# A change to a kernel

A Trainium2 kernel in raw Bass. Each change is traced through the code before it is run; then its result is given, and at the end why.

## The inputs

From the reference program:

~~~python
kernel_name = 'mk_flamingo_gated_d2_seqx_r4_1937d4'
~~~

The reference program's inputs, by name, type and shape:

~~~text
x: float32 [16, 256, 256]
ctx_1024: float32 [16, 77, 256]
mask_1x1xSxS2_fk0: float32 [1, 1, 256, 77]
mask_BxS2_bf0: bool [16, 77]
g_xattn: float32 [2]
g_ffn: float32 [2]
L0_xattn_Wq: float32 [256, 256]
L0_xattn_bq: float32 [256]
L0_xattn_Wk: float32 [256, 256]
L0_xattn_bk: float32 [256]
L0_xattn_Wv: float32 [256, 256]
L0_xattn_bv: float32 [256]
L0_xattn_Wp: float32 [256, 256]
L0_xattn_bp: float32 [256]
L0_ffn_gate_w: float32 [8, 256]
L0_ffn_w1: float32 [8, 256, 256]
L0_ffn_b1: float32 [8, 256]
L0_ffn_w2: float32 [8, 256, 256]
L0_ffn_b2: float32 [8, 256]
L0_ffn_w3: float32 [8, 256, 256]
L0_ffn_b3: float32 [8, 256]
L0_ffn_sw1: float32 [256, 256]
L0_ffn_sb1: float32 [256]
L0_ffn_sw2: float32 [256, 256]
L0_ffn_sb2: float32 [256]
L0_ffn_sw3: float32 [256, 256]
L0_ffn_sb3: float32 [256]
L1_xattn_Wq: float32 [256, 256]
L1_xattn_bq: float32 [256]
L1_xattn_Wk: float32 [256, 256]
L1_xattn_bk: float32 [256]
L1_xattn_Wv: float32 [256, 256]
L1_xattn_bv: float32 [256]
L1_xattn_Wo: float32 [256, 256]
L1_xattn_bo: float32 [256]
L1_xattn_ln1_g: float32 [256]
L1_xattn_ln1_b: float32 [256]
L1_xattn_W1: float32 [256, 1024]
L1_xattn_b1: float32 [1024]
L1_xattn_W2: float32 [1024, 256]
L1_xattn_b2: float32 [256]
L1_xattn_ln2_g: float32 [256]
L1_xattn_ln2_b: float32 [256]
L1_ffn_ln1_g: float32 [256]
L1_ffn_ln1_b: float32 [256]
L1_ffn_w1: float32 [1024, 256]
L1_ffn_b1: float32 [1024]
L1_ffn_ln2_g: float32 [1024]
L1_ffn_ln2_b: float32 [1024]
L1_ffn_w2: float32 [256, 1024]
L1_ffn_b2: float32 [256]
~~~

## The kernel

This version passes the check below. Parts that the changes do not touch are left out, as marked.

~~~python
import numpy as np
from contextlib import ExitStack
import concourse.bass as bass
from concourse import mybir
from concourse.alu_op_type import AluOpType as ALU
F32 = mybir.dt.float32
F32R = mybir.dt.float32r
U8 = mybir.dt.uint8
U32 = mybir.dt.uint32
I32 = mybir.dt.int32
ACT = mybir.ActivationFunctionType
AX = mybir.AxisListType
P = 128
BATCH, SEQ, DIM = 16, 256, 256
CTX = 77
CTXP = CTX + 1
HEADS, HD = 16, 16
EXPERTS = 8
KC = DIM // P
TILES = BATCH * SEQ // P
BT = SEQ // P
# ... lines 22 to 26 left out
MT = 4
MB = TILES // MT
MN = MT * P
HID = 1024
HC = HID // P
EPS = 1e-5
MASKED = -1e30
MATRIX = KC * DIM
# ... lines 35 to 58 left out
    first = chunk * P // CTXP
# ... lines 60 to 70 left out
def after(engine, semaphore, value):
    if not (isinstance(value, int) and value <= 0):
        engine.wait_ge(semaphore, value)
class Block:
    def __init__(self, n, parity, half, base=0):
        self.n, self.z, self.half, self.base = n, parity, half, base
        self.count = n + base
    def next(self):
        return Block(self.n + 1, 1 - self.z, self.half + self.z, self.base)
    def last(self):
        return Block(self.n - 1, 1 - self.z, self.half - (1 - self.z), self.base)
def paired_blocks(engine, count, body, base=0, reach=1):
# ... lines 83 to 129 left out
def flamingo_kernel(nc, d, out, stages=4):
# ... lines 131 to 135 left out
    with root:
        def sb(scope, name, shape, dt=F32):
            return scope.enter_context(nc.sbuf_tensor("s_" + name, shape, dt))
        def sem(name):
            return root.enter_context(nc.semaphore(name))
# ... lines 141 to 149 left out
        gates = sb(root, "gates", [P, 4])
# ... lines 151 to 162 left out
        class AttentionSignals:
# ... lines 164 to 167 left out
            small_in = sem("a_small_in")
            bias_round = sem("a_bias_round")
            bias_split = sem("a_bias_split")
# ... lines 171 to 178 left out
            bn_done = sem("a_bn_done")
            ln_stats = sem("a_ln_stats")
            ln_eps = sem("a_ln_eps")
            ln_rstd = sem("a_ln_rstd")
            ln_done = sem("a_ln_done")
# ... lines 184 to 206 left out
            o_split = sem("a_o_split")
            y_ps = sem("a_y_ps")
            y_done = sem("a_y_done")
            mixed = sem("a_mixed")
# ... lines 211 to 222 stand in the diff
                self.bias_raw = sb(scope, n + "bias_raw", [1, DIM])
                self.bias_hi = sb(scope, n + "bias_hi", [1, DIM], F32R)
                self.bias_lo = sb(scope, n + "bias_lo", [1, DIM], F32R)
                self.bq, self.bk = COL_BQ[stage], COL_BK[stage]
# ... lines 227 to 231 left out
                self.x_hi = sb(scope, n + "x_hi", [P, KC, SEQ], F32R)
                self.x_lo = sb(scope, n + "x_lo", [P, KC, SEQ], F32R)
# ... lines 234 to 253 left out
                if stage == 0:
                    self.mask_raw = sb(scope, n + "mask_raw", [P, BT, CTXP])
                    self.mask = sb(scope, n + "mask", [P, BT, CTXP], F32R)
# ... lines 257 to 263 stand in the diff
                    self.mask = sb(scope, n + "mask", [1, BATCH, CTXP], F32R)
                self.scores = PSUM[:, 0:4, :].rearrange("p (b c) n -> p b c n", b=2)
                self.prob_t_ps = PSUM[:, 4:6, :].rearrange("p c (h n) -> p (c h) n", n=P)[:, 0:PC]
                self.o_ps = PSUM[:, 6, 0:HPC * VW].rearrange("p (h n) -> p h n", n=VW)
                self.o_t_bank = PSUM[:, 6, :]
# ... lines 269 to 275 stand in the diff
                    if s == 1:
# ... lines 277 to 283 stand in the diff
                dve.wait_ge(a.mixed, 2 * b.n + 2)
            def ln_stats(b):
                if a.stage == 0:
                    dve.wait_ge(a.x_in[b.z], 16 * (b.half + 1))
                for t in range(BT):
                    last = dve.bn_stats(a.stats[:, t, :], x[:, bass.ds(BT * b.n + t, 1), :])
                last.then_inc(a.bn_done, 1)
            def ln_aggregate(b):
                if isinstance(b.n, int):
                    dve.wait_ge(a.bn_done, b.count + 1)
                for t in range(BT):
                    last = dve.bn_aggr(a.mv[:, t, :], a.stats[:, t, :])
                last.then_inc(a.ln_stats, 1)
            def ln_apply(b):
                dve.wait_ge(a.ln_rstd, b.count + 1)
# ... lines 299 to 304 left out
                last.then_inc(a.ln_done, 1)
            def x_residue(b):
                dve.wait_ge(a.x_round, b.count + 1)
                dve.tensor_tensor(a.x_lo[:].rearrange("p k n -> p (k n)"), a.misc,
                                  a.x_hi[:].bitcast(F32).rearrange("p k n -> p (k n)"),
                                  ALU.subtract).then_inc(a.x_split, 1)
# ... lines 311 to 317 left out
            def keys_values(b):
# ... lines 319 to 323 left out
                dve.tensor_tensor(a.v[b.z][:, :, 0:HD],
                                  a.misc[0:CTXP, DIM:2 * DIM].rearrange("p (h n) -> p h n", n=HD),
                                  a.bv[:].rearrange("p (h n) -> p h n", n=HD),
                                  ALU.add).then_inc(a.kv_done, 1)
# ... lines 328 to 352 left out
            def residual(b):
# ... lines 354 to 358 left out
                else:
                    kept = z_kept[:, bass.ds(BT * b.n, BT), :]
                    dve.wait_ge(a.ln_kept, b.n + 1)
                    dve.tensor_tensor(kept, y, kept, ALU.add).then_inc(a.y_done, 1)
            dve.wait_ge(consts_done, 1)
            dve.wait_ge(gates_done, 1)
            dve.wait_ge(a.small_in, 32 * (a.stage + 1))
# ... lines 366 to 374 left out
            def body(b, behind, ahead):
# ... lines 376 to 390 left out
                if ahead:
                    x_residue(b.next())
# ... lines 393 to 398 left out
                score_max(b, 3)
                normalise(b, 1)
                if behind:
# ... lines 402 to 407 stand in the diff
            residual(final)
        def attention_on_scalar(act, a):
            def x_rounded(b):
                act.wait_ge(a.xt_ps, b.count + 1)
                after(act, a.q_ps, b.count)
                act.activation(a.x_hi[:].rearrange("p k n -> p (k n)"), a.misc, ACT.Copy).then_inc(a.x_round, 1)
            def q_rounded(b):
                act.wait_ge(a.q_ps, b.count + 1)
                for m in range(KC):
                    last = act.activation(a.q_hi[b.z][:, m, :], a.misc[:, m * SEQ:(m + 1) * SEQ], ACT.Identity,
                                          bias=cols[:, a.bq + m:a.bq + m + 1])
                last.then_inc(a.q_round, 1)
            def exponential(b, j):
                act.wait_ge(a.scores_read, UNITS * b.count + j + 1)
                act.activation(a.prob[j % 2], a.prob[j % 2], ACT.Exp,
                               scale=HD ** -0.5).then_inc(a.exp_done, 1)
            def transposed(b, j):
# ... lines 425 to 427 left out
                act.activation(a.prob_t[j % 2][:], a.prob_t_ps, ACT.Copy).then_inc(a.pt_done, 1)
            def o_rounded(b):
                act.wait_ge(a.ot_ps, b.count + 1)
                act.activation(a.o_hi[:].rearrange("p k n -> p (k n)"), a.o_t_bank, ACT.Copy).then_inc(a.o_round, 1)
# ... lines 432 to 591 left out
        def attention_on_gpsimd(pool, a, z_kept, side_job):
            def split_context(b):
# ... lines 594 to 597 left out
                pool.tensor_tensor(a.ctx_lo[b.z][:], a.ctx[b.z][:], a.ctx_hi[b.z][:].bitcast(F32),
                                   ALU.subtract).then_inc(a.ctx_split, 1)
            def inverse_std(b):
                pool.wait_ge(a.ln_stats, b.count + 1)
                after(pool, a.ln_done, b.count)
                pool.tensor_tensor(a.var_eps[:], a.mv[:, :, 1], eps_tile[:, 0:BT], ALU.add).then_inc(a.ln_eps, 1)
                pool.wait_ge(a.ln_eps, b.count + 1)
                pool.tensor_tensor(a.rstd[:], a.var_eps[:], neghalf[:, 0:BT], ALU.pow).then_inc(a.ln_rstd, 1)
            def keep_query(b):
                pool.wait_ge(a.ln_done, b.count + 1)
                pool.tensor_tensor(z_kept[:, bass.ds(BT * b.n, BT), :], a.xn[:], one([P, BT, DIM]),
                                   ALU.mult).then_inc(a.ln_kept, 1)
            def diagonal_keys(b):
# ... lines 611 to 613 left out
                pool.tensor_tensor(a.k_rest[:], a.k[:], a.k_round[:].bitcast(F32),
                                   ALU.subtract).then_inc(a.k_residue, 1)
                pool.wait_ge(a.k_residue, b.count + 1)
                hm = headmask[:].unsqueeze(2).broadcast_to([P, HPC, CTXP])
                for part, kd in ((a.k, a.kd_hi), (a.k_rest, a.kd_lo)):
                    for m in range(KC):
                        last = pool.tensor_tensor(kd[b.z][:, m], part[:, m, :].unsqueeze(1).broadcast_to([P, HPC, CTXP]),
# ... lines 621 to 646 stand in the diff
            def body(b, behind, ahead):
                if ahead > 1 and a.stage == 1:
                    slots_of(b.next().next())
                if ahead:
                    inverse_std(b.next())
                if ahead > 1 and a.stage == 1:
                    fetch(b.next().next())
                if ahead:
                    diagonal_keys(b.next())
                    if a.stage == 1:
# ... lines 657 to 661 left out
        class TokenSignals:
            bn_done = sem("t_bn_done")
            ln_stats = sem("t_ln_stats")
            ln_rstd = sem("t_ln_rstd")
            ln_done = sem("t_ln_done")
# ... lines 667 to 669 left out
        class Mixture(TokenSignals):
            def __init__(self, scope):
# ... lines 672 to 771 left out
        def mixture_on_sync(sp, m):
# ... lines 773 to 783 left out
            sorted_x, sorted_y = (d[n].rearrange("(t p) c -> p t c", p=P) for n in ("sorted_x", "sorted_y"))
# ... lines 785 to 903 left out
        def mixture_on_vector(dve, m):
            def ln_stats(b):
# ... lines 906 to 912 left out
            def ln_apply(b):
                dve.wait_ge(m.ln_rstd, 2 * (b.n + 1))
                for t in range(MT):
                    xt = x[:, bass.ds(MT * b.n + t, 1), :].rearrange("p o c -> p (o c)")
# ... lines 917 to 1008 left out
            rows = 2 * EXPERTS
# ... lines 1010 to 1024 left out
            def add(b):
# ... lines 1026 to 1043 left out
            def x_residue(g, j):
                dve.wait_ge(m.t_round, SHARED + GROUP * g.n + j + 1)
                dve.tensor_tensor(m.x_lo[j % 2][:, :, 0:P], m.xt_bank[:, :, 0:P], m.x_hi[j % 2][:, :, 0:P].bitcast(F32),
                                  ALU.subtract).then_inc(m.t_split, 1)
# ... lines 1048 to 1064 left out
        def mixture_on_tensor(pe, m):
# ... lines 1066 to 1160 left out
            def down(g, j, w):
# ... lines 1162 to 1164 left out
                pe.wait_ge(m.y_done, SHARED + n)
# ... lines 1166 to 1168 left out
            pe.wait_ge(m.bias_split, 1)
# ... lines 1170 to 1182 left out
            for j in (GROUP - 2, GROUP - 1):
                down(final_group, j, weights(final_group, j))
        class ParameterSignals(TokenSignals):
            small_in = sem("p_small_in")
# ... lines 1187 to 1215 stand in the diff
                self.base = BATCH
                self.const_done = sem("f_const_done")
                self.y_sum = sem("f_y_sum")
                self.bn2_done = sem("f_bn2_done")
                self.agg2_done = sem("f_agg2_done")
                self.ln2_stats = sem("f_ln2_stats")
                self.agg1_done = sem("f_agg1_done")
                self.ln2_rstd = sem("f_ln2_rstd")
                self.out_scaled = sem("f_out_scaled")
                self.out_ready = sem("f_out_ready")
                self.x_done = sem("f_x_done")
                self.x1_scaled = sem("f_x1_scaled")
                self.up_done = sem("f_up_done")
                self.gelu_done = sem("f_gelu_done")
# ... lines 1230 to 1249 stand in the diff
                    act.wait_ge(f.up_done, at + 1)
                    after(act, f.h_split, at - 3)
                    act.activation(f.h[m % 4][:], f.up_ps[:, m % 4], ACT.Gelu,
                                   bias=cols[:, COL_FB1 + m:COL_FB1 + m + 1]).then_inc(f.gelu_done, 1)
                    act.wait_ge(f.gelu_done, at + 1)
                    act.activation(f.h_hi[m % 4][:], f.h[m % 4][:], ACT.Copy).then_inc(f.h_round, 1)
                    if m == HC - 1 and ahead:
                        x_rounded(b.next())
                if not ahead:
# ... lines 1259 to 1265 stand in the diff
            def norm_2(b):
                pool.wait_ge(f.ln2_stats, b.n + 1)
                pool.tensor_tensor(f.rstd2[:], f.var2[:], neghalf[:, 0:MT], ALU.pow).then_inc(f.ln2_rstd, 1)
            norm_1(Block(0, 0, 0, f.base))
            def body(b, behind, ahead):
                for m in range(HC):
                    at = HC * b.n + m
# ... lines 1273 to 1275 left out
                        norm_1(b.next())
                    pool.wait_ge(f.h_round, at + 1)
                    pool.tensor_tensor(f.h_lo[m % 4][:], f.h[m % 4][:], f.h_hi[m % 4][:].bitcast(F32),
                                       ALU.subtract).then_inc(f.h_split, 1)
# ... lines 1280 to 1310 stand in the diff
                                  ALU.subtract).then_inc(f.x_split, 1)
            def sums(b):
                dve.wait_ge(f.y_ps, b.n + 1)
                if isinstance(b.n, int):
# ... lines 1315 to 1317 left out
                dve.tensor_tensor(f.y[:].rearrange("p t c -> p (t c)"), f.y_ps_bank.rearrange("p b n -> p (b n)"),
                                  f.x1[b.z][:].rearrange("p t c -> p (t c)"), ALU.add).then_inc(f.y_sum, 1)
                dve.wait_ge(f.y_sum, b.n + 1)
                for t in range(MT):
                    last = dve.bn_stats(f.stats2[:, t, :], f.y[:, t])
                last.then_inc(f.bn2_done, 1)
            def aggregate_2(b, covered):
                if not covered:
                    dve.wait_ge(f.bn2_done, b.n + 1)
                for t in range(MT):
                    last = dve.bn_aggr(f.mv2[:, t, :], f.stats2[:, t, :])
                last.then_inc(f.agg2_done, 1)
                dve.wait_ge(f.agg2_done, b.n + 1)
                dve.tensor_scalar(f.var2[:], f.mv2[:, :, 1], EPS, None, ALU.add).then_inc(f.ln2_stats, 1)
            def apply_2(b):
                for t in range(MT):
                    last = dve.scalar_tensor_tensor(f.y[:, t], f.y[:, t], f.mv2[:, t, 0:1], f.out_g[:], ALU.subtract, ALU.mult)
# ... lines 1335 to 1337 left out
                for t in range(MT):
                    last = dve.scalar_tensor_tensor(f.y[:, t], f.y[:, t], f.rstd2[:, t:t + 1], f.out_b[:], ALU.mult, ALU.add)
                last.then_inc(f.out_ready, 1)
            def residual(b):
# ... lines 1342 to 1368 stand in the diff
                if not behind:
                    ternary_weights_on_vector(dve, w)
                if ahead:
                    x_residue(b.next())
# ... lines 1373 to 1376 left out
            sums(final)
# ... lines 1378 to 1380 left out
        def ffn_on_tensor(pe, f):
            w1 = [both[:, 0:KC * HID].rearrange("p (k n) -> p k n", k=KC) for both in (ffn_hi, ffn_lo)]
            w2 = [both[:, KC * HID:].rearrange("p (k n) -> p k n", k=HC) for both in (ffn_hi, ffn_lo)]
            def transpose_x(b):
                pe.wait_ge(f.ln_done, b.count + 1)
# ... lines 1386 to 1390 left out
            def up(b, m):
# ... lines 1392 to 1394 left out
                product(pe, f.up_ps[:, m % 4], [(w1[0][:, k, part], w1[1][:, k, part], f.x_hi[b.z][:, k], f.x_lo[b.z][:, k])
                                                for k in range(KC)]).then_inc(f.up_done, 1)
            def down(b, m):
                if m == 0:
                    after(pe, f.y_sum, b.n)
                    for half in range(2):
                        for n, part in enumerate((f.bias_hi, f.bias_lo)):
# ... lines 1402 to 1404 left out
                pe.wait_ge(f.h_split, HC * b.n + m + 1)
                for t in range(MT):
                    part = slice(t * P, (t + 1) * P)
                    last = product(pe, f.y_ps_bank[:, t // 2, t % 2 * DIM:(t % 2 + 1) * DIM],
                                   [(f.h_hi[m % 4][:, part], f.h_lo[m % 4][:, part], w2[0][:, m], w2[1][:, m])],
                                   start=False, stop=m == HC - 1)
# ... lines 1411 to 1426 stand in the diff
                down(b, HC - 2)
                down(b, HC - 1)
            paired_blocks(pe, MB, body, f.base)
        class Ternary(ParameterSignals):
            def __init__(self, scope):
                self.raw = sb(scope, "t_raw", [P, 2, TER_COLS])
                self.code = sb(scope, "t_code", [P, 2, TER_COLS], F32R)
                self.rows_hi = sb(scope, "t_rows_hi", [P, 2, HC, P], F32R)
                self.rows_lo = sb(scope, "t_rows_lo", [P, 2, HC, P], F32R)
                self.sums = sb(scope, "t_sums", [P, 2])
                self.size = sb(scope, "t_size", [P, 2])
                self.scale = sb(scope, "t_scale", [P, 2])
                self.gate = sb(scope, "t_gate", [P, 1])
                self.neg_gate = sb(scope, "t_neg_gate", [P, 1])
                self.base = BATCH + MB
                self.raw_in = sem("r_raw_in")
                self.sums_done = sem("r_sums_done")
                self.total_ps = sem("r_total_ps")
                self.size_done = sem("r_size_done")
                self.code_done = sem("r_code_done")
                self.scale_done = sem("r_scale_done")
                self.bias_scaled = sem("r_bias_scaled")
                self.rows_round = sem("r_rows_round")
                self.rows_split = sem("r_rows_split")
                self.rows_ps = sem("r_rows_ps")
                self.rows_done = sem("r_rows_done")
                self.agg1_done = sem("r_agg1_done")
                self.xk_ps = sem("r_xk_ps")
                self.x_affine = sem("r_x_affine")
                self.up_done = sem("r_up_done")
                self.gelu_done = sem("r_gelu_done")
                self.gh_done = sem("r_gh_done")
                self.bn2_done = sem("r_bn2_done")
                self.agg2_done = sem("r_agg2_done")
                self.norm_step = sem("r_norm_step")
                self.rg_done = sem("r_rg_done")
                self.ht_ps = sem("r_ht_ps")
                self.h_round = sem("r_h_round")
                self.h_split = sem("r_h_split")
                self.y_ps = sem("r_y_ps")
                self.centred = sem("r_centred")
                self.x_shift = sem("r_x_shift")
                self.x_done = sem("r_x_done")
            def work_buffers(self, work):
                two, four = range(2), range(4)
# ... lines 1472 to 1502 left out
        def ternary_weights_on_tensor(pe, w):
            pe.wait_ge(w.sums_done, 1)
            pe.matmul(w.total, ones[:], w.sums[:], start=True, stop=True).then_inc(w.total_ps, 1)
# ... lines 1506 to 1536 left out
        def ternary_on_scalar(act, w):
# ... lines 1538 to 1543 left out
            def x_affine(b, k):
# ... lines 1545 to 1547 left out
                act.activation(w.xa[:, k], w.xt_bank, ACT.Identity, scale=cols[:, COL_G1 + k:COL_G1 + k + 1],
                               bias=cols[:, COL_T1 + k:COL_T1 + k + 1]).then_inc(w.x_affine, 1)
# ... lines 1550 to 1552 left out
            def gelu(b, t):
# ... lines 1554 to 1557 left out
                act.activation(w.h[t % 2][:], w.up_ps[:, t % 2].rearrange("p b n -> p (b n)"), ACT.Gelu,
                               scale=w.size[:, 0:1]).then_inc(w.gelu_done, 1)
            def rounded(b, t):
# ... lines 1561 to 1563 left out
                act.activation(w.h_hi[t % 2][:], w.ht_bank.rearrange("p b (k n) -> p (b k) n", n=P),
                               ACT.Copy).then_inc(w.h_round, 1)
# ... lines 1566 to 1583 left out
        def ternary_on_gpsimd(pool, w):
            pool.wait_ge(f.x_done, MB)
            def inverse_std(b):
                pool.wait_ge(w.ln_stats, b.count + 1)
                pool.tensor_tensor(w.rstd1[:], w.var1[:], neghalf[:, 0:MT], ALU.pow).then_inc(w.ln_rstd, 1)
# ... lines 1589 to 1593 left out
            def norm_2(b, t):
                at = MT * b.n + t
                pool.wait_ge(w.agg2_done, at + 1)
                pool.tensor_tensor(w.var2[t][:], w.mv2[t][:, 1:2], eps_tile[:, 0:1], ALU.add).then_inc(w.norm_step, 1)
                pool.wait_ge(w.norm_step, 2 * at + 1)
                pool.tensor_tensor(w.rstd2[t][:], w.var2[t][:], neghalf[:, 0:1], ALU.pow).then_inc(w.norm_step, 1)
                pool.wait_ge(w.norm_step, 2 * at + 2)
                pool.tensor_tensor(w.rg[t][:], w.rstd2[t][:], w.neg_gate[:], ALU.mult).then_inc(w.rg_done, 1)
            def shift(b):
                pool.wait_ge(w.ln_done, b.count + 1)
                xb = x[:, bass.ds(MT * b.n, MT), :]
# ... lines 1605 to 1611 stand in the diff
                    scale_h(b, t)
                    if t == 1 and ahead:
                        inverse_std(b.next())
                    norm_2(b, t)
# ... lines 1616 to 1618 left out
        def ternary_on_vector(dve, w):
            def stats_1(b):
                for t in range(MT):
                    last = dve.bn_stats(w.stats1[:, t, :], x[:, bass.ds(MT * b.n + t, 1), :])
                last.then_inc(w.bn_done, 1)
            def aggregate_1(b):
                if isinstance(b.n, int):
                    dve.wait_ge(w.bn_done, b.count + 1)
                for t in range(MT):
                    last = dve.bn_aggr(w.mv1[:, t, :], w.stats1[:, t, :])
                last.then_inc(w.agg1_done, 1)
                dve.wait_ge(w.agg1_done, b.n + 1)
                dve.tensor_scalar(w.var1[:], w.mv1[:, :, 1], 1.0 + EPS, EPS * EPS, ALU.mult, ALU.add).then_inc(w.ln_stats, 1)
            def apply_1(b):
                dve.wait_ge(w.ln_rstd, b.count + 1)
                after(dve, w.xk_ps, KC * b.n)
                for t in range(MT):
                    last = dve.tensor_scalar(w.xn[:, t, :], x[:, bass.ds(MT * b.n + t, 1), :].rearrange("p o c -> p (o c)"),
                                             w.mv1[:, t, 0:1], w.rstd1[:, t:t + 1], ALU.subtract, ALU.mult)
                last.then_inc(w.ln_done, 1)
            def x_residue(b):
                dve.wait_ge(w.x_round, b.count + 1)
                dve.tensor_tensor(w.x_lo[b.z][:], w.xa[:], w.x_hi[b.z][:].bitcast(F32), ALU.subtract).then_inc(w.x_split, 1)
# ... lines 1642 to 1647 left out
            def aggregate_2(b, t):
                if isinstance(b.n, int):
                    dve.wait_ge(w.bn2_done, MT * b.n + t + 1)
                dve.bn_aggr(w.mv2[t][:], w.stats2[t][:].rearrange("p c s -> p (c s)")).then_inc(w.agg2_done, 1)
            def residue(b, t):
                dve.wait_ge(w.h_round, MT * b.n + t + 1)
                dve.tensor_tensor(w.h_lo[t % 2][:], w.ht_bank.rearrange("p b (k n) -> p (b k) n", n=P),
                                  w.h_hi[t % 2][:].bitcast(F32), ALU.subtract).then_inc(w.h_split, 1)
            def residual(b, t):
# ... lines 1657 to 1660 left out
                dve.scalar_tensor_tensor(w.y[:], w.mean_row[:], w.mv2[t][:, 0:1], w.y_bank, ALU.mult,
                                         ALU.subtract).then_inc(w.centred, 1)
                dve.wait_ge(w.centred, at + 1)
                if t == 0:
                    dve.wait_ge(w.x_shift, b.n + 1)
                xt = x[:, bass.ds(at, 1), :].rearrange("p o c -> p (o c)")
                dve.scalar_tensor_tensor(xt, w.y[:], w.rg[t][:], xt, ALU.mult, ALU.add).then_inc(w.x_done, 1)
            dve.wait_ge(f.x_done, MB)
# ... lines 1669 to 1675 stand in the diff
            dve.tensor_copy(w.mean_row[:], w.rows_ps_bank[:, 0])
            dve.tensor_scalar(w.shift_row[:], w.b2[:], gates[:, 3:4], None, ALU.mult).then_inc(w.rows_done, 1)
            apply_1(first)
            dve.wait_ge(w.rows_done, 1)
            dve.scalar_tensor_tensor(w.shift_row[:], w.rows_ps_bank[:, 1], w.gate[:], w.shift_row[:], ALU.mult,
                                     ALU.add).then_inc(w.rows_done, 1)
            dve.wait_ge(w.bias_round, 2)
            dve.tensor_tensor(w.b1_lo[:], w.b1[:], w.b1_hi[:].bitcast(F32), ALU.subtract).then_inc(w.bias_split, 1)
            x_residue(first)
            def body(b, behind, ahead):
                for t in range(MT):
                    if t == 2 and ahead:
                        apply_1(b.next())
                    if t == 3 and ahead:
                        x_residue(b.next())
# ... lines 1691 to 1709 left out
        def ternary_on_tensor(pe, w):
            w1 = w.code[:, 0].rearrange("p (k n) -> p k n", k=KC)
            w2 = w.code[:, 1].rearrange("p (k n) -> p k n", k=HC)
            def transpose_x(b, k):
                if k == 0:
                    pe.wait_ge(w.ln_done, b.count + 1)
# ... lines 1716 to 1757 left out
            pe.wait_ge(w.bias_split, 2)
# ... lines 1759 to 1785 left out
        a0 = Attention(0, early_scope)
        early_scope.close()
        mix_scope = root.enter_context(ExitStack())
        mix = Mixture(mix_scope)
        mix_scope.close()
        layer1_scope = root.enter_context(ExitStack())
# ... lines 1792 to 1802 stand in the diff
        side_in = [sem(f"side_in{z}") for z in range(2)]
        side_round = sem("side_round")
        side_split = sem("side_split")
# ... lines 1806 to 1810 left out
        def _(sp):
            def load(a, b):
                if a.stage == 0:
                    after(sp, a.x_in[b.z], 16 * b.half)
                    sp.dma_start(tiles(b), x_dram[:, bass.ds(BT * b.n, BT), :]).then_inc(a.x_in[b.z], 16)
                after(sp, a.ctx_split, b.count - 1)
                sp.dma_start(a.ctx[b.z][:], ctx_dram[bass.ds(b.n, 1)].rearrange("o p k n -> p (o k) n")).then_inc(a.ctx_in[b.z], 16)
# ... lines 1818 to 1824 left out
            def load_moe(b):
                after(sp, side_split, b.count - 1)
                sp.dma_start(moe_raw[b.z][:], d["moe_w"][:, bass.ds(b.n * MOE_CHUNK, MOE_CHUNK)]).then_inc(side_in[b.z], 16)
# ... lines 1828 to 1885 left out
        def _(pool):
# ... lines 1887 to 1911 left out
            def split_ffn(b):
# ... lines 1913 to 1916 left out
                pool.tensor_tensor(ffn_lo[:, part], ffn_raw[b.z][:], ffn_hi[:, part].bitcast(F32),
                                   ALU.subtract).then_inc(side_split, 1)
            if stages > 2:
                pool.wait_ge(mix.y_done, SHARED + SORTED)
# ... lines 1921 to 1929 left out
        def _(act):
            act.dma_start(a0.w_raw[:, 1], d["wa0"][:, 1]).then_inc(a0.w_in[1], 16)
            act.dma_start(a0.w_raw[:, 2], d["wa0"][:, 2]).then_inc(a0.w_in[2], 16)
            act.dma_start(cols[:], d["cols"]).then_inc(consts_in, 16)
            act.dma_start(a0.bv[:], d["bv"][0].partition_broadcast(CTXP)).then_inc(a0.small_in, 16)
            act.dma_start(a0.w_raw[:, 0], d["wa0"][:, 0]).then_inc(a0.w_in[0], 16)
            act.dma_start(a0.bias_raw[:], d["bias"][0:1]).then_inc(a0.small_in, 16)
            act.dma_start(gates_raw[:], d["gates"].partition_broadcast(P)).then_inc(consts_in, 16)
            act.wait_ge(pool_const, 5)
            act.dma_start(a0.mask_raw[:, :, 0:CTX], d["mask_q"].rearrange("(t p) n -> p t n", p=P)).then_inc(a0.mask_in, 16)
            act.dma_start(a0.w_raw[:, 3], d["wa0"][:, 3]).then_inc(a0.w_in[3], 16)
            for n, i in enumerate(WA_ORDER):
                act.wait_ge(a0.w_in[i], 16)
                act.activation(a0.w_hi[:, i].rearrange("p k n -> p (k n)"), a0.w_raw[:, i], ACT.Copy).then_inc(a0.w_round, 1)
                if n == 0:
                    act.wait_ge(consts_in, 32)
                    act.wait_ge(a0.small_in, 32)
                    act.activation(a0.bias_hi[:], a0.bias_raw[:], ACT.Copy).then_inc(a0.bias_round, 1)
                    act.activation(gates[:], gates_raw[:], ACT.Tanh).then_inc(gates_done, 1)
# ... lines 1949 to 1951 left out
            if stages > 2:
                act.wait_ge(mix.y_done, SHARED + SORTED)
                for i in WA_ORDER:
                    act.dma_start(a1.w_raw[:, i], d["wa1"][:, i]).then_inc(a1.w_in[i], 16)
# ... lines 1956 to 1961 stand in the diff
                    if n == 0:
                        act.wait_ge(a1.small_in, 64)
                        act.activation(a1.bias_hi[:], a1.bias_raw[:], ACT.Copy).then_inc(a1.bias_round, 1)
                attention_on_scalar(act, a1)
# ... lines 1966 to 1970 left out
        def _(dve):
            dve.wait_ge(pool_const, 9)
            dve.tensor_copy(a0.ident[:], ident[:]).then_inc(a0.y_done, 1)
            dve.tensor_copy(ones_r[:], ones[:]).then_inc(consts_done, 1)
            dve.wait_ge(a0.bias_round, 1)
            dve.tensor_tensor(a0.bias_lo[:], a0.bias_raw[:], a0.bias_hi[:].bitcast(F32), ALU.subtract).then_inc(a0.bias_split, 1)
            for n, i in enumerate(WA_ORDER):
                dve.wait_ge(a0.w_round, n + 1)
                dve.tensor_tensor(a0.w_lo[:, i].rearrange("p k n -> p (k n)"), a0.w_raw[:, i],
                                  a0.w_hi[:, i].bitcast(F32).rearrange("p k n -> p (k n)"), ALU.subtract).then_inc(a0.w_split, 1)
            dve.wait_ge(a0.mask_in, 16)
            dve.tensor_scalar(a0.mask[:], a0.mask_raw[:], 0.0, MASKED, ALU.is_equal, ALU.mult).then_inc(a0.mask_done, 1)
            attention_on_vector(dve, a0, None)
            if stages > 1:
                mixture_on_vector(dve, mix)
            if stages > 2:
                dve.wait_ge(mix.y_done, SHARED + SORTED)
                dve.wait_ge(a1.bias_round, 2)
                dve.tensor_tensor(a1.bias_lo[:], a1.bias_raw[:], a1.bias_hi[:].bitcast(F32), ALU.subtract).then_inc(a1.bias_split, 1)
                for n, i in enumerate(WA_ORDER):
                    dve.wait_ge(a1.w_round, 4 + n + 1)
                    dve.tensor_tensor(a1.w_lo[:, i].rearrange("p k n -> p (k n)"), a1.w_raw[:, i],
                                      a1.w_hi[:, i].bitcast(F32).rearrange("p k n -> p (k n)"), ALU.subtract).then_inc(a1.w_split, 1)
                dve.wait_ge(a1.mask_in, 32)
                dve.wait_ge(a1.v_ones, 4)
# ... lines 1996 to 2002 stand in the diff
                ternary_on_vector(dve, w)
        @block.tensor
        def _(pe):
# ... lines 2006 to 2008 left out
            if stages > 2:
                attention_on_tensor(pe, a1)
# ... lines 2011 to 2025 left out
~~~

## The check

Each version is built for the chip and then run in the instruction-level simulator with its race detector on. The run must end, and the outputs must be finite and agree with the reference within bounds. A version can fail by a data race, a semaphore race, a deadlock, NaN or inf, wrong values, a read of memory that it has not written, or a refusal by the build. The simulator fills memory that was never written with NaN and refuses most reads of bytes that still belong to an earlier tile.

## Change 1, to the kernel above

~~~diff
--- before.py
+++ after.py
@@ -211,12 +211,12 @@
             slot_copied = sem("a_slot_copied")
             mask_cast = sem("a_mask_cast")
         class Attention(AttentionSignals):
-            def __init__(self, stage, scope, sums=None):
+            def __init__(self, stage, scope, sums=None, w_raw=None):
                 self.stage = stage
                 self.base = BATCH * stage
                 n = f"a{stage}_"
                 two = range(2)
-                self.w_raw = sb(scope, n + "w_raw", [P, 4, MATRIX])
+                self.w_raw = w_raw if stage else sb(scope, n + "w_raw", [P, 4, MATRIX])
                 self.w_hi = sb(scope, n + "w_hi", [P, 4, KC, DIM], F32R)
                 self.w_lo = sb(scope, n + "w_lo", [P, 4, KC, DIM], F32R)
                 self.bv = sb(scope, n + "bv", [CTXP, DIM])
@@ -257,7 +257,7 @@
                     self.ident = sb(scope, n + "ident", [P, P], F32R)
                 else:
                     self.slot = [sb(scope, n + f"slot{z}", [P, BT, 2], U32) for z in two]
-                    self.rows = [sb(scope, n + f"rows{z}", [P, BT, 2, DIM]) for z in two]
+                    self.rows = sb(scope, n + "rows", [P, BT, 2, DIM])
                     self.mask_u8 = sb(scope, n + "mask_u8", [1, BATCH, CTX], U8)
                     late_sums = sums[0:1, TILES // 2:, :].rearrange("p t c -> p (t c)")
                     self.mask_raw = late_sums[:, 0:BATCH * CTXP].rearrange("p (b n) -> p b n", n=CTXP)
@@ -269,7 +269,7 @@
                 self.misc = PSUM[:, 7, :]
         def tiles(b):
             return x[:, bass.ds(BT * b.n, BT), :]
-        def attention_on_vector(dve, a, z_kept):
+        def attention_on_vector(dve, a, z_kept, before_end=None):
             def mixed(b):
                 dve.wait_ge(a.rows_in[b.z], 16 * 2 * BT * (b.half + 1))
                 for s in range(2):
@@ -277,7 +277,7 @@
                         dve.wait_ge(a.mixed, 2 * b.n + 1)
                     for t in range(BT):
                         xt = x[:, bass.ds(BT * b.n + t, 1), :].rearrange("p o c -> p (o c)")
-                        last = dve.scalar_tensor_tensor(xt, a.rows[b.z][:, t, s, :],
+                        last = dve.scalar_tensor_tensor(xt, a.rows[:, t, s, :],
                                                         weight[:, bass.ds(BT * b.n + t, 1), s:s + 1].rearrange("p o c -> p (o c)"),
                                                         xt, ALU.mult, ALU.add)
                     last.then_inc(a.mixed, 1)
@@ -402,6 +402,8 @@
                     residual(b.last())
             paired_blocks(dve, BATCH, body, a.base)
             final = Block(BATCH - 1, 1, (BATCH - 2) // 2, a.base)
+            if before_end:
+                before_end()
             normalise(final, 2)
             normalise(final, 3)
             o_residue(final)
@@ -621,26 +623,28 @@
                                                   hm, ALU.mult)
                 last.then_inc(a.kd_done, 1)
             def slots_of(b):
-                after(pool, a.mixed, 2 * (b.n - 1))
+                after(pool, a.mixed, 2 * b.n)
                 pool.tensor_copy(a.slot[b.z][:], slots[:, bass.ds(BT * b.n, BT), :]).then_inc(a.slot_copied, 1)
                 pool.wait_ge(a.slot_copied, b.n + 1)
             def fetch(b):
                 for t in range(BT):
                     for s in range(2):
-                        pool.indirect_dma_start(a.rows[b.z][:, t, s, :], None, d["sorted_y"],
+                        pool.indirect_dma_start(a.rows[:, t, s, :], None, d["sorted_y"],
                                                 bass.IndirectOffsetOnAxis(ap=a.slot[b.z][:, t, s:s + 1], axis=0)).then_inc(a.rows_in[b.z], 16)
             first = Block(0, 0, 0, a.base)
             if a.stage == 1:
-                for b in (first, first.next()):
-                    slots_of(b)
-                    fetch(b)
+                slots_of(first)
+                fetch(first)
             for z in range(2):
                 pool.memset(a.v[z][:], 1.0)
                 pool.memset(a.pairs[z][:], 0.0)
                 pool.memset(a.v_diagonal[z][:], 0.0).then_inc(a.v_ones, 1)
             split_context(first)
+            if a.stage == 1:
+                slots_of(first.next())
             inverse_std(first)
             if a.stage == 1:
+                fetch(first.next())
                 keep_query(first)
             diagonal_keys(first)
             split_context(first.next())
@@ -1187,29 +1191,13 @@
             bias_round = sem("p_bias_round")
             bias_split = sem("p_bias_split")
         class FeedForward(ParameterSignals):
-            def __init__(self, scope):
-                two, four = range(2), range(4)
-                self.norms = sb(scope, "f_norms", [P, 4, DIM])
-                self.out_g = sb(scope, "f_out_g", [P, DIM])
-                self.out_b = sb(scope, "f_out_b", [P, DIM])
-                self.bias_raw = sb(scope, "f_bias_raw", [1, DIM])
-                self.bias_hi = sb(scope, "f_bias_hi", [1, DIM], F32R)
-                self.bias_lo = sb(scope, "f_bias_lo", [1, DIM], F32R)
+            def __init__(self, scope, w_raw):
+                self.norm1 = sb(scope, "f_norm1", [P, 2, DIM])
                 self.stats1 = sb(scope, "f_stats1", [P, MT, 6])
-                self.stats2 = sb(scope, "f_stats2", [P, MT, 6])
                 self.mv1 = sb(scope, "f_mv1", [P, MT, 2])
-                self.mv2 = sb(scope, "f_mv2", [P, MT, 2])
                 self.var1 = sb(scope, "f_var1", [P, MT])
-                self.var2 = sb(scope, "f_var2", [P, MT])
                 self.rstd1 = sb(scope, "f_rstd1", [P, MT])
-                self.rstd2 = sb(scope, "f_rstd2", [P, MT])
-                self.x1 = [sb(scope, f"f_x1{z}", [P, MT, DIM]) for z in two]
-                self.y = sb(scope, "f_y", [P, MT, DIM])
-                self.x_hi = [sb(scope, f"f_x_hi{z}", [P, KC, MN], F32R) for z in two]
-                self.x_lo = [sb(scope, f"f_x_lo{z}", [P, KC, MN], F32R) for z in two]
-                self.h = [sb(scope, f"f_h{z}", [P, MN]) for z in four]
-                self.h_hi = [sb(scope, f"f_h_hi{z}", [P, MN], F32R) for z in four]
-                self.h_lo = [sb(scope, f"f_h_lo{z}", [P, MN], F32R) for z in four]
+                self.x1 = [w_raw[:, KC * z:KC * (z + 1)].rearrange("p i (k c) -> p (i k) c", k=KC) for z in range(2)]
                 self.up_ps = PSUM[:, 0:4, :]
                 self.y_ps_bank = PSUM[:, 4:6, :]
                 self.xt_bank = PSUM[:, 6:8, :]
@@ -1230,20 +1218,38 @@
                 self.h_round = sem("f_h_round")
                 self.h_split = sem("f_h_split")
                 self.y_ps = sem("f_y_ps")
+            def later_buffers(self, scope):
+                two, four = range(2), range(4)
+                self.norm2 = sb(scope, "f_norm2", [P, 2, DIM])
+                self.out_g = sb(scope, "f_out_g", [P, DIM])
+                self.out_b = sb(scope, "f_out_b", [P, DIM])
+                self.bias_raw = sb(scope, "f_bias_raw", [1, DIM])
+                self.bias_hi = sb(scope, "f_bias_hi", [1, DIM], F32R)
+                self.bias_lo = sb(scope, "f_bias_lo", [1, DIM], F32R)
+                self.stats2 = sb(scope, "f_stats2", [P, MT, 6])
+                self.mv2 = sb(scope, "f_mv2", [P, MT, 2])
+                self.var2 = sb(scope, "f_var2", [P, MT])
+                self.rstd2 = sb(scope, "f_rstd2", [P, MT])
+                self.y = sb(scope, "f_y", [P, MT, DIM])
+                self.x_hi = [sb(scope, f"f_x_hi{z}", [P, KC, MN], F32R) for z in two]
+                self.x_lo = [sb(scope, f"f_x_lo{z}", [P, KC, MN], F32R) for z in two]
+                self.h = [sb(scope, f"f_h{z}", [P, MN]) for z in four]
+                self.h_hi = [sb(scope, f"f_h_hi{z}", [P, MN], F32R) for z in four]
+                self.h_lo = [sb(scope, f"f_h_lo{z}", [P, MN], F32R) for z in four]
         def ffn_on_scalar(act, f):
-            act.wait_ge(a1.y_done, 2 * BATCH + 1)
-            act.wait_ge(side_split, 2 * BATCH)
-            act.dma_start(f.norms[:].rearrange("p r c -> p (r c)"),
-                          d["norms"].rearrange("r c -> (r c)").partition_broadcast(P)).then_inc(f.small_in, 16)
-            act.dma_start(f.bias_raw[:], d["bias"][2:3]).then_inc(f.small_in, 16)
-            act.wait_ge(f.small_in, 32)
-            act.activation(f.bias_hi[:], f.bias_raw[:], ACT.Copy).then_inc(f.bias_round, 1)
-            act.activation(f.out_g[:], f.norms[:, 2], ACT.Copy, scale=gates[:, 1:2])
-            act.activation(f.out_b[:], f.norms[:, 3], ACT.Copy, scale=gates[:, 1:2]).then_inc(f.const_done, 1)
             def x_rounded(b):
                 act.wait_ge(f.xt_ps, b.count + 1)
                 act.activation(f.x_hi[b.z][:], f.xt_bank, ACT.Copy).then_inc(f.x_round, 1)
+            act.wait_ge(a1.y_done, 2 * BATCH + 1)
+            act.wait_ge(side_split, 2 * BATCH)
+            act.dma_start(f.bias_raw[:], d["bias"][2:3]).then_inc(f.small_in, 16)
+            act.dma_start(f.norm2[:].rearrange("p r c -> p (r c)"),
+                          d["norms"][2:4].rearrange("r c -> (r c)").partition_broadcast(P)).then_inc(f.small_in, 16)
             x_rounded(Block(0, 0, 0, f.base))
+            act.wait_ge(f.small_in, 48)
+            act.activation(f.bias_hi[:], f.bias_raw[:], ACT.Copy).then_inc(f.bias_round, 1)
+            act.activation(f.out_g[:], f.norm2[:, 0], ACT.Copy, scale=gates[:, 1:2])
+            act.activation(f.out_b[:], f.norm2[:, 1], ACT.Copy, scale=gates[:, 1:2]).then_inc(f.const_done, 1)
             def body(b, behind, ahead):
                 for m in range(HC):
                     at = HC * b.n + m
@@ -1259,7 +1265,6 @@
                     ternary_rows_on_scalar(act, w)
             paired_blocks(act, MB, body, f.base)
         def ffn_on_gpsimd(pool, f):
-            pool.wait_ge(f.const_done, 1)
             def norm_1(b):
                 pool.wait_ge(f.ln_stats, b.count + 1)
                 pool.tensor_tensor(f.rstd1[:], f.var1[:], neghalf[:, 0:MT], ALU.pow).then_inc(f.ln_rstd, 1)
@@ -1280,31 +1285,37 @@
             paired_blocks(pool, MB, body, f.base)
             final = Block(MB - 1, 1, (MB - 2) // 2, f.base)
             norm_2(final)
+        def stats_1(dve, f, b):
+            for t in range(MT):
+                last = dve.bn_stats(f.stats1[:, t, :], z_sum[:, bass.ds(MT * b.n + t, 1), :])
+            last.then_inc(f.bn_done, 1)
+        def aggregate_1(dve, f, b):
+            if isinstance(b.n, int):
+                dve.wait_ge(f.bn_done, b.count + 1)
+            for t in range(MT):
+                last = dve.bn_aggr(f.mv1[:, t, :], f.stats1[:, t, :])
+            last.then_inc(f.agg1_done, 1)
+            dve.wait_ge(f.agg1_done, b.n + 1)
+            dve.tensor_scalar(f.var1[:], f.mv1[:, :, 1], EPS, None, ALU.add).then_inc(f.ln_stats, 1)
+        def apply_1(dve, f, b):
+            after(dve, f.y_sum, b.n - 1)
+            for t in range(MT):
+                last = dve.scalar_tensor_tensor(f.x1[b.z][:, t, :], z_sum[:, bass.ds(MT * b.n + t, 1), :].rearrange("p o c -> p (o c)"),
+                                                f.mv1[:, t, 0:1], f.norm1[:, 0], ALU.subtract, ALU.mult)
+            last.then_inc(f.x1_scaled, 1)
+            dve.wait_ge(f.x1_scaled, b.n + 1)
+            dve.wait_ge(f.ln_rstd, b.count + 1)
+            for t in range(MT):
+                last = dve.scalar_tensor_tensor(f.x1[b.z][:, t, :], f.x1[b.z][:, t, :], f.rstd1[:, t:t + 1], f.norm1[:, 1],
+                                                ALU.mult, ALU.add)
+            last.then_inc(f.ln_done, 1)
+        def ffn_first_norm_on_vector(dve, f):
+            dve.wait_ge(f.small_in, 16)
+            first = Block(0, 0, 0, f.base)
+            stats_1(dve, f, first)
+            aggregate_1(dve, f, first)
+            apply_1(dve, f, first)
         def ffn_on_vector(dve, f):
-            def stats_1(b):
-                for t in range(MT):
-                    last = dve.bn_stats(f.stats1[:, t, :], z_sum[:, bass.ds(MT * b.n + t, 1), :])
-                last.then_inc(f.bn_done, 1)
-            def aggregate_1(b):
-                if isinstance(b.n, int):
-                    dve.wait_ge(f.bn_done, b.count + 1)
-                for t in range(MT):
-                    last = dve.bn_aggr(f.mv1[:, t, :], f.stats1[:, t, :])
-                last.then_inc(f.agg1_done, 1)
-                dve.wait_ge(f.agg1_done, b.n + 1)
-                dve.tensor_scalar(f.var1[:], f.mv1[:, :, 1], EPS, None, ALU.add).then_inc(f.ln_stats, 1)
-            def apply_1(b):
-                after(dve, f.y_sum, b.n - 1)
-                for t in range(MT):
-                    last = dve.scalar_tensor_tensor(f.x1[b.z][:, t, :], z_sum[:, bass.ds(MT * b.n + t, 1), :].rearrange("p o c -> p (o c)"),
-                                                    f.mv1[:, t, 0:1], f.norms[:, 0], ALU.subtract, ALU.mult)
-                last.then_inc(f.x1_scaled, 1)
-                dve.wait_ge(f.x1_scaled, b.n + 1)
-                dve.wait_ge(f.ln_rstd, b.count + 1)
-                for t in range(MT):
-                    last = dve.scalar_tensor_tensor(f.x1[b.z][:, t, :], f.x1[b.z][:, t, :], f.rstd1[:, t:t + 1], f.norms[:, 1],
-                                                    ALU.mult, ALU.add)
-                last.then_inc(f.ln_done, 1)
             def x_residue(b):
                 dve.wait_ge(f.x_round, b.count + 1)
                 dve.tensor_tensor(f.x_lo[b.z][:], f.xt_bank, f.x_hi[b.z][:].bitcast(F32),
@@ -1342,27 +1353,23 @@
                 dve.wait_ge(f.out_ready, b.n + 1)
                 xb = x[:, bass.ds(MT * b.n, MT), :]
                 dve.tensor_tensor(xb, xb, f.y[:], ALU.add).then_inc(f.x_done, 1)
+            first = Block(0, 0, 0, f.base)
+            x_residue(first)
             dve.wait_ge(f.bias_round, 1)
             dve.tensor_tensor(f.bias_lo[:], f.bias_raw[:], f.bias_hi[:].bitcast(F32), ALU.subtract).then_inc(f.bias_split, 1)
-            dve.wait_ge(a1.y_done, 2 * BATCH + 1)
             dve.wait_ge(f.const_done, 1)
-            first = Block(0, 0, 0, f.base)
-            stats_1(first)
-            aggregate_1(first)
-            apply_1(first)
-            x_residue(first)
             def body(b, behind, ahead):
                 if behind:
                     sums(b.last())
                 if ahead:
                     if behind:
                         dve.wait_ge(f.bn2_done, b.n)
-                    stats_1(b.next())
+                    stats_1(dve, f, b.next())
                 if behind:
                     aggregate_2(b.last(), ahead)
                 if ahead:
-                    aggregate_1(b.next())
-                    apply_1(b.next())
+                    aggregate_1(dve, f, b.next())
+                    apply_1(dve, f, b.next())
                 if behind:
                     apply_2(b.last())
                     residual(b.last())
@@ -1411,16 +1418,19 @@
                 if m == HC - 1:
                     last.then_inc(f.y_ps, 1)
             pe.wait_ge(side_split, 2 * BATCH)
-            pe.wait_ge(f.bias_split, 1)
+            pe.wait_ge(a1.y_done, 2 * BATCH + 1)
             transpose_x(Block(0, 0, 0, f.base))
             def body(b, behind, ahead):
                 up(b, 0)
                 up(b, 1)
                 for m in range(2, HC):
                     up(b, m)
+                    if m == 2 and not behind:
+                        pe.wait_ge(f.bias_split, 1)
                     down(b, m - 2)
+                    if m == HC - 3 and not behind:
+                        ternary_weights_on_tensor(pe, w)
                 if not behind:
-                    ternary_weights_on_tensor(pe, w)
                     pe.wait_ge(w.size_done, 1)
                 if ahead:
                     transpose_x(b.next())
@@ -1605,7 +1615,7 @@
                 pool.tensor_tensor(xb, xb, w.shift_row[:].unsqueeze(1).broadcast_to([P, MT, DIM]),
                                    ALU.add).then_inc(w.x_shift, 1)
             inverse_std(Block(0, 0, 0, w.base))
-            pool.wait_ge(w.small_in, 80)
+            pool.wait_ge(w.small_in, 96)
             pool.wait_ge(w.rows_done, 2)
             def body(b, behind, ahead):
                 for t in range(MT):
@@ -1669,7 +1679,7 @@
             first = Block(0, 0, 0, w.base)
             stats_1(first)
             aggregate_1(first)
-            dve.wait_ge(w.small_in, 80)
+            dve.wait_ge(w.small_in, 96)
             dve.wait_ge(w.scale_done, 1)
             dve.tensor_scalar(w.b1[:], w.b1[:], w.scale[0:1, 0:1], None, ALU.mult).then_inc(w.bias_scaled, 1)
             dve.wait_ge(w.rows_ps, 1)
@@ -1792,11 +1802,13 @@
         z_sum = sb(layer1_scope, "z_sum", [P, TILES, DIM])
         ffn_hi = sb(layer1_scope, "ffn_hi", [P, FFN_COLS], F32R)
         ffn_lo = sb(layer1_scope, "ffn_lo", [P, FFN_COLS], F32R)
+        a1_w_raw = sb(layer1_scope, "a1_w_raw", [P, 4, MATRIX])
+        f = FeedForward(layer1_scope, a1_w_raw)
         att1_scope = layer1_scope.enter_context(ExitStack())
         ffn_raw = [sb(att1_scope, f"ffn_raw{z}", [P, FFN_CHUNK]) for z in range(2)]
-        a1 = Attention(1, att1_scope, z_sum)
+        a1 = Attention(1, att1_scope, z_sum, a1_w_raw)
         att1_scope.close()
-        f = FeedForward(layer1_scope)
+        f.later_buffers(layer1_scope)
         w = Ternary(layer1_scope)
         layer1_scope.close()
         w.work_buffers(root)
@@ -1956,6 +1968,8 @@
                 act.dma_start(a1.bv[:], d["bv"][1].partition_broadcast(CTXP)).then_inc(a1.small_in, 16)
                 act.dma_start(a1.bias_raw[:], d["bias"][1:2]).then_inc(a1.small_in, 16)
                 act.dma_start(a1.mask_u8[:], d["mask_k"]).then_inc(a1.mask_in, 16)
+                act.dma_start(f.norm1[:].rearrange("p r c -> p (r c)"),
+                              d["norms"][0:2].rearrange("r c -> (r c)").partition_broadcast(P)).then_inc(f.small_in, 16)
                 for n, i in enumerate(WA_ORDER):
                     act.wait_ge(a1.w_in[i], 32)
                     act.activation(a1.w_hi[:, i].rearrange("p k n -> p (k n)"), a1.w_raw[:, i], ACT.Copy).then_inc(a1.w_round, 1)
@@ -1996,7 +2010,7 @@
                 dve.tensor_copy(a1.mask_raw[:, :, 0:CTX], a1.mask_u8[:]).then_inc(a1.mask_cast, 1)
                 dve.wait_ge(a1.mask_cast, 1)
                 dve.tensor_scalar(a1.mask[:], a1.mask_raw, MASKED, None, ALU.mult).then_inc(a1.mask_done, 1)
-                attention_on_vector(dve, a1, z_sum)
+                attention_on_vector(dve, a1, z_sum, lambda: ffn_first_norm_on_vector(dve, f))
             if stages > 3:
                 ffn_on_vector(dve, f)
             if stages == 4:
~~~

### Trace

**1. Diff, in order.**
- `Attention`: stage 1 takes `w_raw` from outside. `rows` becomes one buffer `[P,2,2,256]` (4 KiB) instead of two.
- `attention_on_vector` gains `before_end`, called between the loop and `normalise(final, 2)`.
- `slots_of` waits for `2 * b.n`. The second prologue fetch moves behind `split_context` and `inverse_std`.
- `FeedForward` is split. `norm1`, `stats1`, `mv1`, `var1` and `rstd1` stay early, `x1` is a view of `w_raw`, and the rest goes to `later_buffers`.
- `ffn_on_scalar` is reordered and waits for `small_in` 48. Pool loses its `const_done` wait.
- The `stats_1` family is hoisted. DVE runs the first norm inside attention 1 and loses its own `y_done` wait.
- PE waits for `a1.y_done` instead of `bias_split`, waits for `bias_split` at m=2, and runs the ternary total at m=5.
- The ternary `small_in` waits go from 80 to 96. Allocation order changes, and an ACT DMA loads `norm1`.

**2. Can a fetch overwrite `rows` before it is read?**
`mixed(b)` increments `a.mixed` twice, so it stands at 2(b+1) after block b.
- Block 0: `after` skips value 0, and the buffer is new.
- Block 1: the wait is 2, so block 0's reads are finished.
- Middle, block 8: the wait is 16, which is block 7 finished.
- Block 15: the wait is 30, which is block 14 finished.

`fetch(b)` always follows `slots_of(b)` on Pool. Block b-1's DMAs had landed, because DVE waited for the whole `16 * 2 * BT * (b.half + 1)` before mixing. `rows_in` stays one semaphore per parity. `slot[z]` was last read by fetch b-2, which is complete by the same chain. The wait now names the right block.

**3. Does the stricter wait deadlock?**
In the prologue `slots_of(first.next())` needs `mixed(first)`. DVE needs `v_ones` 4 before attention 1, and the memsets that give it come before this wait. `split_context(first)` also precedes it.
`inverse_std(first)` comes next and waits for statistics of the mixed x, so the new wait asks for something earlier than the following one already does. In the body, `slots_of(b+2)` waits for mixed b+1, and `inverse_std(b+1)` right after needs `ln_stats` of b+1. No cycle is added.

**4. Is `w_raw` dead when `x1` is written?**
`x1[z]` is `w_raw[:, 2z:2z+2]`, `[P,2,512]`, viewed as `[P,4,256]`, which is the old shape.
ACT's reads end in `w_round`, which DVE awaited through `a1.w_round, 4 + n + 1`. DVE's own residue reads end in `w_split`; PE waits for it before its work in attention 1, and DVE waits for PE's results in the 16 blocks of work between. The first write comes after the loop, so the alias is clean on the printed readers.

**5. Is the early norm's input ready?**
Feed-forward block 0 reads `z_sum` tiles 0 to 3, which are attention blocks 0 and 1. DVE's residuals finished them long before block 15.
The Trainium skill warns that a DVE read just behind a DVE write is unsafe without a semaphore. Here the y bank is shared with later projections, so later PE results awaited by DVE stand between. Inside the new code the chain is explicit: `bn_done` 17 (`b.n` is an int), `agg1_done` 1, `x1_scaled` 1 and `ln_rstd` 17.
`norm1` is awaited at `small_in` 16. The other two feed-forward loads are issued only after `a1.y_done` 33, which DVE reaches later, so no other printed increment can meet that wait.

**6. Can DVE hang on `ln_rstd` 17?**
Pool increments it in `norm_1`, after leaving attention 1. The removed `pool.wait_ge(f.const_done, 1)` would have closed a cycle: `const_done` needs `y_done` 33, which needs DVE past `before_end`. It is gone.
Does Pool's last trip need DVE's tail? The printed body prepares only later blocks. Its side job needs `side_round`, which Pool raises itself; ACT's body is left out. ACT's four exponentials for block 15 need scores that DVE supplies inside its loop, since `score_max(b, 3)` precedes `before_end`. Nothing printed makes Pool depend on `normalise(final, 2)`.

**7. What did the removed waits guard?**
Pool's first feed-forward writes go to `rstd1`, which lies outside the attention scope. Its `h_lo` writes follow `h_round`, and so ACT's `y_done` wait.
DVE's `x_lo` follows `x_round`, behind the same wait. `bias_lo` follows `bias_round`. `stats2` and `y` come after `const_done`.
PE's new `a1.y_done` 33 guards `xt_bank` (banks 6 and 7), which the final attention block still uses while `ln_done` is already 17. It is needed, and it is present.

**8. ACT and bias order.**
ACT runs `x_rounded(first)`, then waits for 48 and writes the bias and the constants. `x_rounded` needs PE's transpose, which needs `ln_done`, `y_done` and `side_split`. DVE does `x_residue` and then `bias_lo`.
PE runs up 0 to 2, waits for `bias_split`, then `down(0)`, the first user of the bias. The chain is acyclic.

**9. Counts of `small_in`.**
The old total was 32 plus 48 for the ternary loads, giving 80. Now it is 16+32+48 = 96, and both printed waits follow. Where the ternary loads are issued is left out.

**10. The moved ternary matmul.**
At m=5 PE has issued up 0 to 5 and down 0 to 3. `sums_done` presumably comes from DVE, after `apply_1` of block 1. That needs Pool's `norm_1(next)`, whose trip number is left out. Pool can round off trips 0 to 5 and enter trip 6, so only a placement after the trip-6 `h_round` wait, such as trip 7, would hang; no such line is printed.
`w.total`'s bank is also left out. `size_done` still guards the next transpose, and `xt_bank` is idle since block 0's residue.

**11. Memory and operands.**
Attention 1 loses 4 KiB of rows and gains 2 KiB of `norm1` plus under 200 bytes, so it shrinks. The feed-forward total is unchanged: `w_raw`'s 8 KiB replaces the two `x1` buffers and `norms` is only split.
ACT loads `norm1` after the same `mix.y_done` wait as the weights. All moved compute operands are fp32 SBUF tiles on the engines that had them.

**12. Weighing.**
No fault closes on the printed lines. The riskiest new access is the single `rows` buffer, closed by `after(pool, a.mixed, 2 * b.n)`. The riskiest new wait is `ln_rstd` inside attention, freed by the removal of Pool's `const_done` wait. Remaining doubt lies in unseen side-job and ternary lines, where a hang would be the likeliest failure. The forecast is that the version passes.

Verdict before the run: it passes the check (chance of passing: 80 in 100).

### Result

The version passed the check.

## Why change 1 passed

A near version failed with a semaphore race:

~~~text
SemaphoreRace: DVE (I-4908) waits for semaphore $167 p_small_in >= 80, which can be met by Activation (I-2953) (incremented it to 64), Activation (I-2954) (incremented it to 80) and also by Activation (I-2954) (incremented it to 80), Activation (I-2955) (incremented it to 96): on hardware the wait may pass after either.
~~~

From that version to this one:

~~~diff
--- before.py
+++ after.py
@@ -1616,5 +1616,5 @@
                                    ALU.add).then_inc(w.x_shift, 1)
             inverse_std(Block(0, 0, 0, w.base))
-            pool.wait_ge(w.small_in, 80)
+            pool.wait_ge(w.small_in, 96)
             pool.wait_ge(w.rows_done, 2)
             def body(b, behind, ahead):
@@ -1680,5 +1680,5 @@
             stats_1(first)
             aggregate_1(first)
-            dve.wait_ge(w.small_in, 80)
+            dve.wait_ge(w.small_in, 96)
             dve.wait_ge(w.scale_done, 1)
             dve.tensor_scalar(w.b1[:], w.b1[:], w.scale[0:1, 0:1], None, ALU.mult).then_inc(w.bias_scaled, 1)
~~~

The easiest break is the count on `p_small_in`. `ffn_on_scalar` used to issue two loads on it, `norms` and `bias_raw`, which gives 32. Now three use it: `norm1`, issued before attention 1, then `bias_raw` and `norm2`, which gives 48. That is why ACT waits for `act.wait_ge(f.small_in, 48)`. The three later increments in the message bring the total from 48 to 96.

The passing version waits for that full total on both engines: `pool.wait_ge(w.small_in, 96)` and `dve.wait_ge(w.small_in, 96)`. The near version kept 80 in both. The message shows DVE's 80 being met either by I-2953 and I-2954 or by I-2954 and I-2955. One ternary load could therefore still be missing when DVE goes on. Before the change 80 was the total (32 plus 48), and that protected the same lines.

The deciding rule, from the message, is that a wait which different increments can meet is a race. The Trainium skill's DMA page supports it: DMAs in flight that share a semaphore may fill each other's count, so only the full total means all data landed. The message names DVE; Pool's identical wait likely had the same fault.

`dve.wait_ge(f.small_in, 16)` is safe because ACT issues the next loads only after `act.wait_ge(a1.y_done, 2 * BATCH + 1)`, which DVE completes later.

The trace in hindsight. The forecast was right. Step 9 decided it: 16+32+48 = 96, with both printed waits following; the near version's message confirms the steps to 64, 80 and 96. Step 5 closed the early 16, and step 6 found the removed `const_done` wait that would have closed a cycle. One remark is false, without effect on the forecast: step 11 calls all moved compute operands fp32 SBUF tiles, but the moved write of `bias_hi` goes to an F32R tile and the moved `x_residue(first)` reads `f.xt_bank`, which is PSUM. Step 5's remark on the y bank, step 6 on ACT's body and Pool's side job, and step 10 on the place of `norm_1(b.next())`, on `sums_done` and on the bank of `w.total` rested on left-out lines. The pass settles, for the checker, that none of these hangs or races; the chip was not run.

To carry over. When a change splits or adds a DMA on a semaphore shared by several stages, recount every wait on it, those of later stages on other engines too. A wait below the full total of the loads in flight can pass with one of them missing.
